# A change to a kernel

A Trainium2 kernel in raw Bass. Each change is traced through the code before it is run; then its result is given, and at the end why.

## The inputs

From the reference program:

~~~python
kernel_name = 'mk_hybrid_d2_jaxref_r8_71ad12'
~~~

The reference program's inputs, by name, type and shape:

~~~text
L0_attn_a_hidden_states: float32 [1, 2048, 128]
L0_attn_a_Wq: float32 [128, 128]
L0_attn_a_bq: float32 [128]
L0_attn_a_Wk: float32 [128, 128]
L0_attn_a_bk: float32 [128]
L0_attn_a_Wv: float32 [128, 128]
L0_attn_a_bv: float32 [128]
L0_attn_a_Wo: float32 [128, 128]
L0_attn_a_bo: float32 [128]
L0_attn_b_Wi: float32 [128, 128]
L0_attn_b_Wp: float32 [128, 128]
L0_attn_b_palette: float32 [128, 16, 16]
L0_attn_b_W1: float32 [17, 64]
L0_attn_b_b1: float32 [64]
L0_attn_b_W2: float32 [64, 64]
L0_attn_b_b2: float32 [64]
L0_attn_b_Wc: float32 [64, 2]
L0_attn_b_bc: float32 [2]
L0_attn_b_Wm: float32 [64, 1]
L0_attn_b_bm: float32 [1]
L0_attn_b_Wo: float32 [1, 128, 128]
L0_ffn_w_shared_in: float32 [128, 256]
L0_ffn_w_shared_out: float32 [128, 128]
L0_ffn_w1_shared: float32 [128, 256]
L0_ffn_w2: float32 [8, 128, 128]
L0_ffn_w_gate: float32 [128, 8]
L0_ffn_gate_bias: float32 [8]
L1_attn_a_wq: float32 [128, 128]
L1_attn_a_wk: float32 [128, 128]
L1_attn_a_wv: float32 [128, 128]
L1_attn_a_wo: float32 [128, 128]
L1_attn_b_q_w: float32 [128, 128]
L1_attn_b_k_w: float32 [128, 128]
L1_attn_b_v_w: float32 [128, 128]
L1_attn_b_o_w: float32 [128, 128]
L1_attn_b_cs_w1: float32 [32, 128]
L1_attn_b_cs_b1: float32 [32]
L1_attn_b_cs_w2: float32 [16, 32]
L1_attn_b_cs_b2: float32 [16]
L1_attn_b_decay_params: float32 [16, 8]
L1_ffn_gate_w: float32 [8, 128]
L1_ffn_expert_bias: float32 [8]
L1_ffn_w_up: float32 [8, 176, 128]
L1_ffn_w_down: float32 [8, 128, 176]
L1_ffn_shared_w_up: float32 [176, 128]
L1_ffn_shared_w_down: float32 [128, 176]
~~~

## The kernel

This version passes the check below. Parts that the changes do not touch are left out, as marked.

~~~python
from contextlib import ExitStack
import numpy as np
import concourse.bass as bass
from concourse import mybir
F32 = mybir.dt.float32
BF16 = mybir.dt.bfloat16
U32 = mybir.dt.uint32
I32 = mybir.dt.int32
ALU = mybir.AluOpType
ACT = mybir.ActivationFunctionType
AX = mybir.AxisListType.X
T = 2048
# ... lines 13 to 21 stand in the diff
GONE = -3.3e38
CAP = 10.0
SHRINK = 0.9
HU = 176 * 8
class Ev:
    every = []
    def __init__(self, nc, ctx, name, names, step=1):
        self.sem = ctx.enter_context(nc.semaphore(name))
# ... lines 30 to 33 left out
    def __call__(self, name):
        assert self.names[self.k % len(self.names)] == name, (name, self.names, self.k)
        self.k += 1
        return self.sem, self.step
    def at(self, name, c):
        return self.sem, self.step * (len(self.names) * c + self.place[name])
    def total(self):
        return self.sem, self.step * self.k
class Once:
    def __init__(self, engine):
        self.engine, self.seen = engine, {}
    def wait_ge(self, sem, val):
        if self.seen.get(id(sem), 0) < val:
            self.seen[id(sem)] = val
            self.engine.wait_ge(sem, val)
class Banks:
    def __init__(self, banks):
        self.banks, self.until, self.n, self.of = banks, [()] * len(banks), 0, {}
    def take(self, key, *until):
        k = self.n % len(self.banks)
        self.n += 1
        old, self.until[k] = self.until[k], until
        self.of[key] = self.banks[k]
        return self.banks[k], old
class Stage:
    pass
def fill(slots, n):
    k = 0
    for _ in slots:
        k += 1
        yield
    assert k <= n, (k, n)
    for _ in range(n - k):
# ... lines 67 to 74 stand in the diff
        _program(nc, t, ctx)
def _program(nc, t, ctx):
    made = [0]
    def sb(shape, dt=F32):
        made[0] += 1
        return ctx.enter_context(nc.sbuf_tensor(f"sb{made[0]}", shape, dt))
    def two(shape, dt=F32):
        return [sb(shape, dt), sb(shape, dt)]
    def one(shape, dt=F32):
        return [sb(shape, dt)] * 2
# ... lines 85 to 92 stand in the diff
    NC_ = t["cst"].shape[1]
    cst = sb([128, NC_])
    off = [0]
    def cpart(n):
        o = off[0]
        off[0] += n
# ... lines 99 to 104 stand in the diff
    w1p, w2p, wcm, b12, bcm = sb([128, 256]), sb([128, 128]), sb([128, 6]), sb([128, 2]), sb([128, 3])
    wsi, wso, wex, wga, gb = sb([128, 512]), sb([128, 128]), sb([128, 1024]), sb([128, 8]), sb([1, 8])
    lqkv, lwo = sb([128, 384]), sb([128, 128])
    rqk, rvx, rof = sb([128, 256]), sb([128, 1024]), sb([128, 1024])
# ... lines 109 to 123 left out
    wsem = {g: ctx.enter_context(nc.semaphore(f"w_{g}")) for g in [*groups, "cst", "bf"]}
    wval = {**{g: 16 * len(v) for g, v in groups.items()}, "cst": 16, "bf": 16 * 5}
    def loaded(g):
        return wsem[g], wval[g]
# ... lines 128 to 134 stand in the diff
    flg, fl = sb([128, 2 * NT]), sb([128, 2])
    FV, FP = ev("flag_V", ["sum", "is"]), ev("flag_P", ["sum"])
    def norm(s, src, xt_done, tile=lambda c: c % NT):
        s.st, s.xn, s.xt, s.src, s.xt_done = two([128, 16]), one([128, 128]), one([128, 128]), src, xt_done
        s.tile = tile
    f = Stage()
# ... lines 141 to 162 stand in the diff
    o_.G = ev("out_G", ["u0", "u1", "m0", "a0", "b0", "c0", "m1", "a1", "b1", "c1", "cl"])
    o_.P2, o_.A2 = ev("out_P2", ["T", "mm"]), ev("out_A2", ["oT", "x"])
    o_.dT, o_.pu, o_.pm, o_.oo = one([128, 128]), two([128, 512]), two([128, 512]), one([128, 256])
    Sh = sb([128, 1024])
    sl = Stage()
    sl.S, sl.V = ev("slow_S", ["q", "k", "v", "out", "back"], 16), ev("slow_V", ["o"])
    a_ = Stage()
    a_.name = "ffn0"
    a_.P = ev("ffn0_P", LN_P + ["gt", "in", "tn", "bc0", "bc1", "mm"])
    a_.A = ev("ffn0_A", LN_A + ["lg", "th", "ab", "ex", "sT", "x"])
    a_.V = ev("ffn0_V", LN_V + ["mx", "g1", "g2", "rc", "m", "ix", "cp", "a", "b", "s1", "s2", "hw0", "hw1"])
    a_.G = ev("ffn0_G", LN_G + ["ng", "p", "ad"])
# ... lines 175 to 185 left out
    p_ = Stage()
    p_.name = "pal"
    p_.P = ev("pal_P", LN_P + ["ip", "rT", "t0", "t1", "t2", "t3", "gm", "h0", "h1", "k0", "k1", "z"]
              + [f"acc{k}" for k in range(8)] + ["mm"])
    p_.A = ev("pal_A", LN_A + ["b", "q0", "q1", "it", "pt", "t0", "t1", "t2", "t3", "h0", "h1", "k0", "k1", "th",
                               "ex", "ab", "rl", "c", "x"])
    p_.V = ev("pal_V", LN_V + ["lg", "m1", "x1", "mr", "m2", "x2", "i1", "fi", "cl", "z", "mx", "rc"])
    p_.G = ev("pal_G", LN_G + ["g1", "ga", "gb", "gc", "gd", "r", "n1", "n2", "k0", "k1", "d1", "d2", "ng", "f1", "f2",
                               "u1", "wk", "u4"] + [f"pr{k}" for k in range(8)])
    p_.lP, p_.lA = ev("pal_lP", ["l"]), ev("pal_lA", ["l"])
    p_.V0, p_.G0 = ev("pal_V0", ["i", "z"]), ev("pal_G0", ["d"])
    def logit(e, c, j):
        return e.sem, j + 1 + 40 * (c // NT) + sum(i // 4 + 1 for i in range(c % NT))
    p_.cs, p_.tab, p_.dsc = ev("pal_cs", ["cs"], 16), ev("pal_tab", ["tab"], 16), ev("pal_dsc", ["dsc"], 16)
    p_.rel, p_.gat = ev("pal_rel", ["rel"] * 4, 16), ev("pal_gat", ["gat"] * 15, 16)
    norm(p_, lambda c: a_.A.at("x", f2(c)), lambda c: p_.P.at("ip", c))
    PhT, LG, GA = sb([128, T]), sb([128, T]), sb([128, 15, 128])
    PT = sb([128, 128 * 16 + 16])
    hats = sb([128, 2, 15, 16])
    p_.bb, p_.r, p_.h, p_.n, p_.it = sb([128, 512]), one([128, 256]), one([128, 256]), two([128, 16]), one([128, 128])
# ... lines 206 to 211 stand in the diff
    l_.A = ev("lin_A", LN_A + ["v1", "v2", "vv", "ex", "s0", "s1", "s2", "yT", "x"])
    l_.G = ev("lin_G", LN_G + ["one", "q", "u0", "u1", "u2", "m0", "m1", "m2", "r", "y"])
    l_.V = ev("lin_V", LN_V + ["r0", "r1", "r2", "rc"])
    norm(l_, lambda c: a_.A.at("x", f4(c)), lambda c: l_.P.at("in", c))
    l_.q, l_.S, l_.y, l_.ea = one([128, 400]), sb([128, 1152]), one([128, 432]), o_.pu[0]
# ... lines 217 to 219 left out
    b_.P = ev("ffn1_P", LN_P + ["gt", "tn", "u0", "b0", "u1", "b1", "u2", "b2", "sh", "mm"])
    b_.A = ev("ffn1_A", LN_A + ["xb", "th", "sT", "r0", "r1", "h0", "r2", "h1", "s1", "s2", "h2", "x"])
    b_.V = ev("ffn1_V", LN_V + ["m", "ix", "cp", "a", "b", "s1", "s2", "v0", "v1", "v2"])
    b_.G = ev("ffn1_G", LN_G + ["b", "p", "ad", "g1", "g2"])
# ... lines 224 to 234 left out
    d_.P = ev("dec_P", LN_P + ["qk", "cw", "v0", "v1", "mm"])
    d_.A = ev("dec_A", LN_A + ["qk", "t", "l", "x"])
    d_.V = ev("dec_V", LN_V + ["p0", "p1"] + [f"s{k}" for k in range(8)])
    d_.G = ev("dec_G", LN_G + ["l1", "l2", "c0", "q0", "c1", "q1"])
# ... lines 239 to 241 left out
    end = ev("out", ["x"], 16)
    def chain(stages):
        def of(c):
# ... lines 245 to 261 stand in the diff
                if n < NT:
                    scan(n, k, 0)
                    ahead += [g for at, g in later if at == k]
                ahead = [g for g in ahead if next(g, 0) is None]
                live = [g for g in live if next(g, 0) is None]
                if n < NT:
                    scan(n, k, 1)
                elif not live:
                    break
            n += 1
# ... lines 272 to 280 left out
    def _(e):
        w = Once(e)
        def bank(key, *until):
            b, old = bk.take(key, *until)
            for sem, val in old:
                w.wait_ge(sem, val)
            return b
        def norm(s, c):
# ... lines 289 to 292 left out
            w.wait_ge(*loaded("cst"))
            w.wait_ge(*s.A.at("xn", c))
            e.transpose(b[:, 0:128], s.xn[c % 2][:, :], ident).then_inc(*s.P("T"))
            yield
        def front(c):
            yield from norm(f, c)
            b = bank(("front", "qkv", c), f.A.at("pv", c))
            w.wait_ge(*loaded("front"))
            w.wait_ge(*f.A.at("xt", c))
            e.matmul(b[:, 0:384], f.xt[c % 2][:, :], wq[:, :], start=True, stop=False)
            e.matmul(b[:, 0:384], ones[0:1, :], bq[:, :], start=False, stop=True).then_inc(*f.P("qkv"))
            yield
            if c >= NT:
                return
# ... lines 307 to 313 stand in the diff
            e.transpose(b[:, 128:256], f.pv[c % 2][:, :], ident).then_inc(*f.P2("kv"))
            yield
        def gram(c):
            for j in range(4):
                yield
                b = bank(("gram", j, c), (g_.A.sem, 4 * c + j + 1))
                w.wait_ge(*loaded("cst"))
                w.wait_ge(g_.G.sem, 4 * c + j + 1)
# ... lines 322 to 356 stand in the diff
                    b = bank(("out", h, c), o_.A.at(f"Sh{h}", c))
                    w.wait_ge(*o_.G.at(f"u{h}", c))
                    w.wait_ge(*o_.A.at(f"Sh{h}", c - 1))
# ... lines 360 to 366 left out
            else:
                w.wait_ge(*sl.S.at("back", c - NT))
            b = bank(("out", "T", c), o_.A2.at("oT", c))
            e.transpose(b[:, 0:128], o_.oo[c % 2][:, 0:128], ident).then_inc(*o_.P2("T"))
            yield
            b = bank(("out", "mm", c), o_.A2.at("x", c))
            w.wait_ge(*loaded("out"))
            w.wait_ge(*x_in(c))
            w.wait_ge(*o_.A2.at("oT", c))
            e.matmul(b[:, 0:128], o_.oo[c % 2][:, 128:256], woT[:, :], start=True, stop=False)
            e.matmul(b[:, 0:128], ones[0:1, :], bo[:, :], start=False, stop=False)
            e.matmul(b[:, 0:128], ident, X[:, i, :], start=False, stop=True).then_inc(*o_.P2("mm"))
            yield
        def turn(s, c):
            b = bank((s.name, "tn", c), s.A.at("sT", c))
            w.wait_ge(*loaded("bf"))
# ... lines 383 to 385 left out
        def ffn0(s, number):
            def of(tile_c):
# ... lines 388 to 390 left out
                w.wait_ge(*loaded("ffn0"))
# ... lines 392 to 394 left out
                e.matmul(b[:, 0:8], ones[0:1, :], gb[:, :], start=False, stop=True).then_inc(*s.P("gt"))
# ... lines 396 to 420 left out
                e.matmul(b[:, 0:128], ident, X[:, s.tile(c), :], start=False, stop=True).then_inc(*s.P("mm"))
                yield
            return of
        def pal_(c):
# ... lines 425 to 482 left out
            for p in range(2):
                w.wait_ge(*p_.A.at(f"k{p}", c))
                hv = p_.H2[p][:, :].rearrange("p (c k) -> p c k", k=16)
                for q in range(2):
                    rows = slice(64 * p + 32 * q, 64 * p + 32 * q + 32)
# ... lines 488 to 586 left out
                e.matmul(b[:, 0:128], ident, X[:, s.tile(c), :], start=False, stop=True).then_inc(*s.P("mm"))
                yield
            return of
        def dec_(c):
# ... lines 591 to 619 left out
            x.then_inc(*d_.P("mm"))
# ... lines 621 to 624 left out
        w.wait_ge(*loaded("pal"))
        e.matmul(b[:, 0:128], pal[:, 0:128], wo2[:, :], start=True, stop=True)
        e.matmul(b[:, 128:256], pal[:, 128:256], wo2[:, :], start=True, stop=True).then_inc(*PP("pw"))
# ... lines 628 to 630 left out
        e.matmul(b[0:1, 0:1], fl[:, 0:1], ones[:, 0:1], start=True, stop=True).then_inc(*FP("sum"))
# ... lines 632 to 635 left out
    def _(e):
# ... lines 637 to 648 left out
        def front(c):
            yield from norm(f, c)
            yield
            ss = f.ss[c % 2]
            w.wait_ge(*f.G.at("z", c - 2))
            w.wait_ge(*f.A.at("sq", c))
            e.tensor_reduce(ss[:, 0:32], f.sq[:, :].rearrange("p (h d) -> p h d", d=8), AX, ALU.add).then_inc(*f.V("ss"))
            yield
            yield
# ... lines 658 to 697 stand in the diff
                ins.then_inc(loop, 1)
                e.wait_ge(loop, 1)
# ... lines 700 to 723 left out
            e.tensor_copy(sm[:, 19:20], sm[:, 18:19]).then_inc(*sl.V("o"))
# ... lines 725 to 728 left out
        def pick(s, c, key, val):
# ... lines 730 to 736 left out
            w.wait_ge(*loaded("cst"))
# ... lines 738 to 880 left out
        def dec_(c):
# ... lines 882 to 886 left out
            for h in range(2):
                if c < NT - 1:
                    w.wait_ge(*p_.P.at("k1", c + 1))
                w.wait_ge(*d_.A.at("qk", c))
                w.wait_ge(*d_.P.at(f"v{h}", c))
                e.tensor_tensor(d_.pv[h][:, :].rearrange("p (f t) -> p f t", f=4),
                                bk.of["dec", "v", h, c][:, :].rearrange("p (f t) -> p f t", f=4),
                                qk[:, 128:256].unsqueeze(1).to_broadcast([128, 4, 128]), ALU.mult).then_inc(*d_.V(f"p{h}"))
# ... lines 895 to 899 left out
            for k in range(8):
# ... lines 901 to 903 left out
                                     ALU.mult, ALU.add).then_inc(*d_.V(f"s{k}"))
                if k % 2:
# ... lines 906 to 913 stand in the diff
        w.wait_ge(*loaded("pal"))
        fast(front, gram, tile, scan)
# ... lines 916 to 920 left out
        e.tensor_scalar(flag[:, :], bk.of["flag"][0:1, 0:1], 0.0, None, ALU.is_gt).then_inc(*FV("is"))
# ... lines 922 to 925 left out
    def _(e):
        w = Once(e)
        def norm(s, c):
# ... lines 929 to 932 left out
            w.wait_ge(*s.P.at("T", c - 1))
            w.wait_ge(*s.G.at("ln", c))
            e.activation(xn[:, :], X[:, s.tile(c), :], ACT.Identity, bias=st[:, 11:12],
                         scale=st[:, 9:10]).then_inc(*s.A("xn"))
            yield
            w.wait_ge(*s.xt_done(c - 1))
            w.wait_ge(*s.P.at("T", c))
            e.activation(xt[:, :], bk.of[s.name, "T", c][:, 0:128], ACT.Copy).then_inc(*s.A("xt"))
            yield
        def add(s_P, s_A, key, c, i):
            w.wait_ge(*s_P.at("mm", c))
            e.activation(X[:, i, :], bk.of[key][:, 0:128], ACT.Copy).then_inc(*s_A("x"))
        def front(c):
            kq, ss = KQ[c % 4], f.ss[c % 2]
            yield from norm(f, c)
            b = bk.of["front", "qkv", c]
            w.wait_ge(*f.V.at("ss", c - 1))
# ... lines 950 to 956 stand in the diff
            e.activation(kq[:, :], b[:, 0:256], ACT.Copy).then_inc(*f.A("kq"))
            w.wait_ge(*f.P2.at("kv", min(c - 2, NT - 1)))
            e.activation(f.pv[c % 2][:, :], b[:, 256:384], ACT.Copy).then_inc(*f.A("pv"))
            yield
            yield
            w.wait_ge(*f.G.at("mx", c))
            e.activation(ss[:, 0:32], ss[:, 32:64], ACT.Sqrt).then_inc(*f.A("rt"))
            yield
            yield
# ... lines 966 to 1001 stand in the diff
                    at = slice(512 * h, 512 * h + 512)
                    w.wait_ge(*o_.G.at(f"m{h}", c - 1))
                    w.wait_ge(*o_.P.at(f"s{h}", c))
                    e.activation(Sh[:, at], bk.of["out", h, c][:, :], ACT.Copy).then_inc(*o_.A(f"Sh{h}"))
                    w.wait_ge(*o_.G.at(f"c{h}", c - 1))
                    w.wait_ge(*o_.A.at(f"Sh{h}", c))
                    e.activation(o_.pm[h][:, :], Sh[:, at], ACT.Square).then_inc(*o_.A(f"sq{h}"))
                    w.wait_ge(*PG.at("n100", 0))
# ... lines 1010 to 1014 left out
            w.wait_ge(*o_.P2.at("mm", c - 1))
            w.wait_ge(*o_.P2.at("T", c))
            e.activation(oo[:, 128:256], bk.of["out", "T", c][:, 0:128], ACT.Copy,
                         scale=-1.0 if c < NT else 1.0).then_inc(*o_.A2("oT"))
# ... lines 1019 to 1021 left out
        def ffn0(s, number):
            def of(tile_c):
# ... lines 1024 to 1029 left out
                e.activation(t[:, 68:76], bk.of[s.name, "gt", c][:, 0:8], ACT.Copy).then_inc(*s.A("lg"))
                w.wait_ge(*s.V.at("g2", c - 1))
                w.wait_ge(*s.P.at("in", c))
                e.activation(s.th[:, :].rearrange("p (u t) -> p u t", u=2), b3[:, :, 0, :], ACT.Tanh,
                             scale=0.5).then_inc(*s.A("th"))
                e.activation(s.ab[:, :], bk.of[s.name, "in", c][:, :], ACT.Copy).then_inc(*s.A("ab"))
# ... lines 1036 to 1047 left out
                add(s.P, s.A, (s.name, "mm", c), c, s.tile(c))
                yield
            return of
        def turn(s, c):
# ... lines 1052 to 1169 left out
        def ffn1(s, number):
            def of(tile_c):
# ... lines 1172 to 1185 left out
                for k, m in enumerate((512, 512, 384)):
# ... lines 1187 to 1189 left out
                    e.activation(s.r[k][:, 0:m], bk.of[s.name, "u", k, c][:, 0:m], ACT.Relu).then_inc(*s.A(f"r{k}"))
# ... lines 1191 to 1193 left out
                w.wait_ge(*s.P.at("mm", c - 1))
# ... lines 1195 to 1197 left out
                e.activation(sh[:, 0:128], bk.of[s.name, "sh", c][:, 0:128], ACT.Relu).then_inc(*s.A("s1"))
                e.activation(sh[0:48, 128:256], bk.of[s.name, "sh", c][0:48, 128:256], ACT.Relu).then_inc(*s.A("s2"))
# ... lines 1200 to 1202 left out
                add(s.P, s.A, (s.name, "mm", c), c, s.tile(c))
                yield
            return of
        def square(s, c, k):
            m = (512, 512, 384)[k]
            w.wait_ge(*s.P.at("mm", c - 1))
            w.wait_ge(*s.V.at(f"v{k}", c))
            e.activation(s.h[c % 2][:, 512 * k:512 * k + m], s.r[k][:, 0:m], ACT.Square).then_inc(*s.A(f"h{k}"))
        def dec_(c):
            yield from norm(d_, c)
            b = bk.of["dec", "qk", c]
            w.wait_ge(*d_.G.at("q1", c - 1))
            w.wait_ge(*d_.P.at("qk", c))
            e.activation(d_.qk[c % 2][:, :], b[:, 0:256], ACT.Copy).then_inc(*d_.A("qk"))
# ... lines 1217 to 1219 left out
            w.wait_ge(*PG.at("hb", 0))
            w.wait_ge(*d_.V.at("s7", c - 1))
            w.wait_ge(*d_.P.at("cw", c))
            e.activation(d_.l[c % 2][:, 0:128], bk.of["dec", "cw", c][:, 0:128], ACT.Tanh, bias=hb2[:, :],
                         scale=0.5).then_inc(*d_.A("l"))
# ... lines 1225 to 1230 left out
                      (ffn1(b_, f6), N_FFN1), (dec_, N_DEC), (ffn1(b_, f8), N_FFN1)])
        w.wait_ge(*PP.at("pw", 0))
        e.activation(palWo[:, :], bk.of["prep"][:, 0:256], ACT.Copy).then_inc(*PA("pw"))
# ... lines 1234 to 1240 stand in the diff
    @block.gpsimd
    def _(e):
        w = Once(e)
        def norm(s, c):
# ... lines 1245 to 1248 left out
            w.wait_ge(*loaded("cst"))
# ... lines 1250 to 1258 left out
        def front(c):
            kq, ss = KQ[c % 4], f.ss[c % 2]
            yield from norm(f, c)
            yield
            w.wait_ge(*f.V.at("ss", c))
            e.tensor_scalar(ss[:, 32:64], ss[:, 0:32], 1e-24, None, ALU.max).then_inc(*f.G("mx"))
            yield
            yield
            w.wait_ge(*f.V.at("rc", c))
            e.tensor_tensor(ss[:, 0:32], ss[:, 64:96], ss[:, 64:96], ALU.mult).then_inc(*f.G("q2"))
            w.wait_ge(*f.G.at("q2", c))
            e.tensor_tensor(ss[:, 0:32], ss[:, 0:32], ss[:, 32:64], ALU.mult).then_inc(*f.G("h2"))
            w.wait_ge(*f.G.at("h2", c))
            e.tensor_scalar(ss[:, 0:32], ss[:, 0:32], -0.5, 1.5, ALU.mult, ALU.add).then_inc(*f.G("h"))
            w.wait_ge(*f.G.at("h", c))
            e.tensor_tensor(ss[:, 64:96], ss[:, 64:96], ss[:, 0:32], ALU.mult).then_inc(*f.G("rs"))
            kv = kq[:, :].rearrange("p (h d) -> p h d", d=8)
            w.wait_ge(*f.A.at("kq", c))
            w.wait_ge(*f.G.at("rs", c))
# ... lines 1278 to 1298 stand in the diff
            if c >= NT:
                return
            kq, dT, oo = KQ[c % 4], o_.dT[c % 2], o_.oo[c % 2]
            yield
            w.wait_ge(*f.A2.at("kn", c))
            w.wait_ge(*o_.A.at("dT", c))
# ... lines 1305 to 1314 left out
            for h in range(2):
# ... lines 1316 to 1327 left out
                w.wait_ge(*o_.P2.at("T", c - 1))
# ... lines 1329 to 1383 left out
            e.tensor_scalar(h[:, 0:128], r[:, 0:128], nr[:, 4:5], 1.0, ALU.mult, ALU.mult).then_inc(*p_.G("k0"))
            e.tensor_scalar(h[:, 128:256], r[:, 128:256], nr[:, 5:6], 1.0, ALU.mult, ALU.mult).then_inc(*p_.G("k1"))
# ... lines 1386 to 1509 left out
        def dec_(c):
# ... lines 1511 to 1514 left out
            w.wait_ge(*PG.at("b2", 0))
# ... lines 1516 to 1536 left out
        e.dma_start(identb[:, :], t["cst"][:, 0:128]).then_inc(wsem["bf"], 16)
# ... lines 1538 to 1540 left out
        w.wait_ge(*loaded("dec"))
        e.tensor_scalar(hb2[:, :], cb2[:, :], 0.5, None, ALU.mult).then_inc(*PG("hb"))
        w.wait_ge(*PA.at("bt", 0))
        e.tensor_scalar(bse[:, 1:2], bse[:, 0:1], 0.05, 0.05, ALU.mult, ALU.add).then_inc(*PG("b1"))
        e.tensor_scalar(bse[:, 2:3], bse[:, 0:1], 0.55, 0.55, ALU.mult, ALU.add).then_inc(*PG("b2"))
        e.memset(n100[:, :], -CAP * CAP).then_inc(*PG("n100"))
        e.memset(PT[:, 2048:2064], 0.0).then_inc(*PG("zp"))
        e.memset(zrow[:, :], 0.0).then_inc(*PG("zr"))
# ... lines 1549 to 1553 left out
    def _(e):
        w = Once(e)
        def x_load(k, c):
            e.dma_start(X[:, 4 * k:4 * k + 4, :],
                        t["x"].rearrange("(i p) d -> p i d", p=128)[:, 4 * k:4 * k + 4, :]).then_inc(xld[k], 16)
# ... lines 1559 to 1565 stand in the diff
                w.wait_ge(*f.A.at("pv", c))
                w.wait_ge(*f.G.at("z", c))
# ... lines 1568 to 1581 stand in the diff
        def out(c):
            if c >= NT:
                i = c - NT
                src = t["qkv"][128 * i:128 * i + 128, :].rearrange("t (a h d) -> a h t d", a=3, h=16)
# ... lines 1586 to 1596 stand in the diff
            yield
        def pal_(c):
            i = c % NT
# ... lines 1600 to 1607 left out
            w.wait_ge(*p_.G.at("k1", c))
# ... lines 1609 to 1621 left out
            for q in range(4):
                e.dma_start(p_.rl[32 * q + 16:32 * q + 17, :].rearrange("a (c k) -> a c k", k=16),
                            dscr[128 * i + 32 * q:128 * i + 32 * q + 32, :].unsqueeze(0)).then_inc(*p_.rel("rel"))
# ... lines 1625 to 1636 left out
        e.dma_start(cst[:, :], t["cst"]).then_inc(wsem["cst"], 16)
        for g, parts in groups.items():
            for to, name in parts:
                e.dma_start(to[:, :], t[name]).then_inc(wsem[g], 16)
# ... lines 1641 to 1643 left out
        w.wait_ge(*PG.at("zr", 0))
# ... lines 1645 to 1652 left out
def constants():
    p = np.arange(128)
    eye = np.eye(128)
    cols = [eye, p[:, None] <= p[None, :], p[:, None] // 8 == p[None, :] // 8, (p[:, None] == 127) & (p[None, :] >= 0),
            np.where(p[None, :] <= p[:, None], 0.0, NEG)]
# ... lines 1658 to 1664 stand in the diff
    c, s = np.cos(ang), np.sin(ang)
    cs = np.concatenate([c, c, -s, s], axis=1).astype(np.float32)
    cs = np.ascontiguousarray(cs.reshape(NT, 128, 256).transpose(1, 0, 2).reshape(128, NT * 256))
    sel = (np.arange(HU)[None, :] // 176 == np.arange(24)[:, None] % 8).astype(np.float32)
    return np.ascontiguousarray(cst), cs, sel
def kernel(**inputs):
    import concourse.bacc as _bacc
    from concourse.bass_utils import run_bass_kernel_spmd as _run
    I = {k: np.asarray(v) for k, v in inputs.items()}
    nc = _bacc.Bacc("TRN2", target_bir_lowering=False, num_devices=1)
    cst, cs, sel = constants()
# ... lines 1676 to 1692 left out
    arrays = {
# ... lines 1694 to 1700 left out
        "b12": np.stack([np.tile(b("b1"), 2), np.tile(b("b2"), 2)], axis=1),
        "bcm": np.tile(np.concatenate([b("bc"), b("bm")])[None, :], (128, 1)),
# ... lines 1703 to 1707 left out
        "sel": sel, "one8": np.tile(np.eye(8, dtype=np.float32), (3, 1)),
# ... lines 1709 to 1726 left out
~~~

## The check

Each version is built for the chip and then run in the instruction-level simulator with its race detector on. The run must end, and the outputs must be finite and agree with the reference within bounds. A version can fail by a data race, a semaphore race, a deadlock, NaN or inf, wrong values, a read of memory that it has not written, or a refusal by the build. The simulator fills memory that was never written with NaN and refuses most reads of bytes that still belong to an earlier tile.

## Change 1, to the kernel above

~~~diff
--- before.py
+++ after.py
@@ -13,9 +13,13 @@
 D = 128
 NT = T // 128
 B = 8
-LW = 2 * B - 1
-STEPS = 2
-SLOTS = 128 // STEPS
+NPAIR = 64
+SLOTS = NPAIR
+HIST = 14
+LW = HIST + 1
+ROW = HIST + 4
+COMB = 8
+BIG = 3.0e38
 BETA = 0.9
 CUTS = ((0, 6), (6, 11), (11, 16))
 NEG = -3.0e38
@@ -67,8 +71,8 @@
         yield
 LN_V, LN_G, LN_A, LN_P = ["bs", "ba"], ["le", "lr", "lm", "ln"], ["xn", "xt"], ["T"]
 N_LN = 4
-N_FRONT = N_LN + 6
-N_GRAM = 9
+N_FRONT = N_LN + 7
+N_GRAM = 11
 N_OUT, N_FFN0, N_PAL, N_LIN, N_FFN1, N_DEC = 7, N_LN + 11, N_LN + 60, N_LN + 11, N_LN + 12, N_LN + 11
 def program(nc, t):
     with ExitStack() as ctx:
@@ -85,8 +89,8 @@
     def ev(name, names, step=1):
         return Ev(nc, ctx, name, names, step)
     banks = [ctx.enter_context(nc.psum_tensor(f"ps{i}", [128, 512], F32)) for i in range(8)]
-    psc, pss, pb = banks[0], banks[1], banks[2]
-    bk = Banks(banks[3:])
+    psS, psP, psD, pb = banks[0:4]
+    bk = Banks(banks[4:])
     flag = ctx.enter_context(nc.sbuf_tensor("flag", [1, 1], I32))
     loop = ctx.enter_context(nc.semaphore("loop"))
     X = sb([128, NT, 128])
@@ -99,6 +103,7 @@
         return cst[0:128, o:o + n]
     ident, triu, blk, last, neg = [cpart(128) for _ in range(5)]
     keep, iota8, mhalf, tpos, iota16, ones = cpart(16), cpart(8), cpart(2), cpart(16), cpart(16), cpart(128)
+    blk4, sign = cpart(32), cpart(1)
     wq, bq = sb([128, 384]), sb([1, 384])
     woT, bo = sb([128, 128]), sb([1, 128])
     wip, pal, wo2 = sb([128, 256]), sb([128, 256]), sb([128, 128])
@@ -128,7 +133,7 @@
     xld = [ctx.enter_context(nc.semaphore(f"x{k}")) for k in range(4)]
     def x_in(c):
         return xld[c % NT // 4], 16 * (c // NT + 1)
-    PP, PA, PV, PG = ev("prep_P", ["pw"]), ev("prep_A", ["pw", "bt"]), ev("prep_V", ["zW", "zK", "nk"]), \
+    PP, PA, PV, PG = ev("prep_P", ["pw"]), ev("prep_A", ["pw", "bt"]), ev("prep_V", ["zK", "zZ", "zD", "zP", "bP", "q1", "q2", "q3", "q4", "nk"]), \
         ev("prep_G", ["hb", "b1", "b2", "n100", "zp", "zr"])
     PD = ev("prep_D", ["zrow"], 16)
     palWo, hb2, bse, n100, negk, zrow = sb([128, 256]), sb([128, 1]), sb([128, 4]), sb([128, 1]), sb([128, 15]), sb([1, 128])
@@ -141,22 +146,34 @@
     f.name = "front"
     f.V, f.G = ev("front_V", LN_V + ["ss", "rc"]), ev("front_G", LN_G + ["mx", "q2", "h2", "h", "rs", "z"])
     f.A, f.P = ev("front_A", LN_A + ["sq", "kq", "pv", "rt"]), ev("front_P", LN_P + ["qkv"])
-    f.A2, f.P2, f.S2 = ev("front_A2", ["kT", "vT", "kn"]), ev("front_P2", ["kv"]), ev("front_S2", ["kb"] * 16, 16)
+    f.A2, f.P2 = ev("front_A2", ["kT", "kp", "k0", "k2", "v0", "v2", "z0", "z2", "kn"]), ev("front_P2", ["kv"])
+    f.V2 = ev("front_V2", ["kz"])
     f.D = ev("front_D", ["qk", "v"], 16)
     norm(f, x_in, lambda c: f.P.at("qkv", c))
     KQ = [sb([128, 256]) for _ in range(4)]
-    KB = [sb([128, 4, 128]) for _ in range(3)]
     f.sq, f.ss, f.pv = sb([128, 256]), two([128, 96]), two([128, 128])
-    KT, W, DL = sb([128, T + 16]), sb([128, T + 16]), sb([128, 512])
+    KT = [sb([128, HIST + 128]) for _ in range(3)]
+    KM, VM, KZT = [[sb(x) for _ in range(3)] for x in ([128, NPAIR, 3], [128, NPAIR, 3], [128, 512])]
+    KZ = sb([128, 16, 32])
     g_ = Stage()
     g_.G, g_.P, g_.A = ev("gram_G", ["k"] * 4), ev("gram_P", ["s"] * 4), ev("gram_A", ["ac"] * 4)
+    g_.B, g_.M = ev("gram_B", ["b"] * 4), ev("gram_M", ["k1", "v1"])
     g_.pp = two([128, 32 * LW])
-    AC = two([128, 128, LW])
+    AC = two([128, NPAIR, 3, LW])
     NB = T // B
     sc = Stage()
-    sc.clip, sc.col, sc.mask, sc.add = [ctx.enter_context(nc.semaphore(f"scan_{x}")) for x in ("clip", "col", "mask", "add")]
-    sc.o, sc.dT, sc.p, sc.mm = [ctx.enter_context(nc.semaphore(f"scan_{x}")) for x in ("o", "dT", "p", "mm")]
-    SBR, dTb = two([128, 128]), two([128, 128])
+    sc.mul, sc.run, sc.turn, sc.p, sc.mask, sc.mm, sc.add, sc.ds, sc.first, sc.q, sc.back = [
+        ctx.enter_context(nc.semaphore(f"scan_{x}"))
+        for x in ("mul", "run", "turn", "p", "mask", "mm", "add", "ds", "first", "q", "back")]
+    SB, R, DS = two([128, 32]), two([128, 32]), two([128, 128])
+    Q = sb([128, 32, 3 * ROW])
+    def at(buf, o, *dims):
+        ap = buf[:, :]
+        return bass.AP(ap.tensor, ap.offset + o, [list(ap.ap[0]), *[list(d) for d in dims]])
+    def prow(t, j):
+        return 3 * ROW * (4 * (t % 2) + j)
+    def dat(i, par):
+        return 16 + i + COMB * (ROW - 1 + 2 * ROW * par)
     o_ = Stage()
     o_.name = "out"
     o_.P, o_.A = ev("out_P", ["dT", "s0", "s1"]), ev("out_A", ["dT", "Sh0", "sq0", "fl0", "Sh1", "sq1", "fl1"])
@@ -206,6 +223,8 @@
     p_.u, p_.s, p_.csb, p_.z, p_.c = two([128, 16], U32), two([128, 160]), one([128, 256]), sb([128, 48]), sb([128, 256])
     p_.rl, p_.H1, p_.H2, p_.pr = sb([128, 512]), two([128, 512]), two([128, 512]), two([128, 512])
     table, dscr = t["table"], t["dscr"]
+    sl.q, sl.k = LG[0:16, 0:1024], LG[0:16, 1024:2048]
+    sl.v, sl.o = [x[0:16, :, :, :].rearrange("p a b c -> p (a b c)")[:, 0:1024] for x in AC]
     l_ = Stage()
     l_.name = "lin"
     l_.P = ev("lin_P", LN_P + ["in", "s0", "s1", "s2", "yT", "mm"])
@@ -245,17 +264,19 @@
             for s, n in stages:
                 yield from fill(s(c), n)
         return of
-    def fast(front, gram, tile, scan):
-        for c in (0, 1):
-            for _ in front(c):
-                pass
+    def fast(front, gram, tile, scan, first=lambda: None):
+        for _ in front(0):
+            pass
         for _ in gram(0):
             pass
+        for _ in front(1):
+            pass
+        first()
         ahead, live, n = [], [], 0
         while n < NT or live:
             if n < NT:
                 later = [(0, fill(front(n + 2), N_FRONT))] if n + 2 < NT else []
-                later += [(N_FRONT + 2, fill(gram(n + 1), N_GRAM))] if n + 1 < NT else []
+                later += [(N_FRONT + 1, fill(gram(n + 1), N_GRAM))] if n + 1 < NT else []
             if 0 < n <= NT:
                 live.append(tile(n - 1))
             for k in range(SLOTS):
@@ -307,7 +328,7 @@
             yield
             yield
             yield
-            b = bank(("front", "kv", c), f.A2.at("vT", c))
+            b = bank(("front", "kv", c), f.A2.at("z2", c))
             w.wait_ge(*f.A.at("pv", c))
             w.wait_ge(*f.G.at("z", c))
             e.transpose(b[:, 0:128], KQ[c % 4][:, 128:256], ident)
@@ -322,35 +343,36 @@
                 e.matmul(b[:, 0:32 * LW], blk, g_.pp[j % 2][:, :], start=True, stop=True).then_inc(*g_.P("s"))
                 yield
         def scan(n, k, late):
-            gb_, q = divmod(k, 4)
-            g = 16 * n + gb_
-            if g == 0 or g + 1 == NB:
+            if not late:
                 return
-            j, o = divmod(g - 1, 16)
-            rows = slice(32 * (o % 4), 32 * (o % 4) + B)
-            if q == 0 and late:
-                w.wait_ge(sc.add, g - 1)
-                w.wait_ge(sc.clip, B * g)
-                at = 128 * (j % 4) + B * o
-                e.matmul(psc[rows, 0:128], DL[:, at:at + B], ident, start=True, stop=True).then_inc(sc.o, 1)
-            if q == 1 and late:
-                w.wait_ge(*f.S2.at("kb", j))
-                w.wait_ge(sc.mask, g - 1)
-                w.wait_ge(sc.dT, g)
-                e.matmul(pss[:, 0:128], KB[j % 3][rows, o // 4, :], dTb[g % 2][rows, :], start=g == 1, stop=True,
-                         skip_group_check=True).then_inc(sc.p, 1)
-            if q == 3 and not late:
-                w.wait_ge(*f.A2.at("kT", B * (g + 1) // 128))
-                w.wait_ge(sc.add, g - 1)
-                w.wait_ge(sc.mask, g)
-                e.matmul(psc[:, 256:256 + B], SBR[g % 2][:, :], KT[:, B * (g + 1):B * (g + 2)], start=True,
-                         stop=True).then_inc(sc.mm, 1)
+            g, j = 16 * n + k // 4 - 1, k % 4
+            if g < 0 or g + 2 >= NB:
+                return
+            c, o = divmod(g, 16)
+            if j == 0:
+                w.wait_ge(*f.V2.at("kz", c))
+                w.wait_ge(sc.turn, g + 1)
+                for q in range(4):
+                    rows = slice(32 * q, 32 * q + 32)
+                    x = e.matmul(psS[rows, 0:32], KZT[c % 3][rows, 32 * o:32 * o + 32], R[g % 2][rows, :], start=g == 0,
+                                 stop=True, skip_group_check=True)
+                x.then_inc(sc.p, 1)
+            if j == 2:
+                c2, o2 = divmod(g + 2, 16)
+                w.wait_ge(*g_.M.at("k1", c2))
+                w.wait_ge(sc.mask, g + 1)
+                for q in range(4):
+                    rows = slice(32 * q, 32 * q + 32)
+                    x = e.matmul(psS[rows, 64:76], SB[g % 2][rows, :],
+                                 KM[c2 % 3][rows, 4 * o2:4 * o2 + 4, :].rearrange("p a b -> p (a b)"), start=True, stop=True,
+                                 skip_group_check=True)
+                x.then_inc(sc.mm, 1)
         def out(c):
             i = c % NT
             if c < NT:
                 b = bank(("out", "dT", c), o_.A.at("dT", c))
-                w.wait_ge(sc.clip, 128 * (c + 1))
-                e.transpose(b[:, 0:128], DL[:, 128 * (c % 4):128 * (c % 4) + 128], ident).then_inc(*o_.P("dT"))
+                w.wait_ge(sc.ds, 8 * (c + 1))
+                e.transpose(b[:, 0:128], DS[c % 2][:, :], ident).then_inc(*o_.P("dT"))
                 yield
                 yield
                 for h in range(2):
@@ -658,40 +680,76 @@
             w.wait_ge(*f.A.at("rt", c))
             e.reciprocal(ss[:, 64:96], ss[:, 0:32]).then_inc(*f.V("rc"))
             yield
+            if c >= NT:
+                return
+            yield
+            yield
+            w.wait_ge(sc.p, 16 * (c - 2))
+            w.wait_ge(*f.A2.at("z2", c))
+            e.transpose(KZT[c % 3][:, :], KZ[:, :, :].rearrange("p a b -> p (a b)")).then_inc(*f.V2("kz"))
+            yield
         def gram(c):
             yield
         def scan(n, k, late):
             if not late:
                 return
-            for s in (128 * n + 2 * k, 128 * n + 2 * k + 1):
-                g, r = divmod(s, B)
-                base = 0 < g < NB - 1
-                d = DL[:, s % 512:s % 512 + 1]
-                w.wait_ge(*f.A2.at("vT", min(n + 1, NT - 1)))
-                w.wait_ge(*o_.P.at("dT", n - 4))
-                w.wait_ge(sc.col, s)
-                e.tensor_scalar(d, W[:, s:s + 1], -1.0, 1.0, ALU.max, ALU.min).then_inc(sc.clip, 1)
-                if base and r == 5:
-                    w.wait_ge(sc.mm, g - 2)
-                    w.wait_ge(sc.p, g)
-                    e.tensor_tensor(SBR[g % 2][:, :], pss[:, 0:128], blk, ALU.mult).then_inc(sc.mask, 1)
-                if base and r == 7:
-                    at = B * (g + 1)
-                    w.wait_ge(sc.mm, g)
-                    w.wait_ge(sc.col, s)
-                    e.tensor_tensor(W[:, at:at + B], W[:, at:at + B], psc[:, 256:256 + B], ALU.add).then_inc(sc.add, 1)
-                m = min(LW - r, T - 1 - s)
-                if m > 0:
-                    if r == 7:
-                        w.wait_ge(sc.add, min(g, NB - 2))
-                    w.wait_ge(*g_.A.at("ac", n))
-                    w.wait_ge(sc.clip, s + 1)
-                    e.scalar_tensor_tensor(out=W[:, s + 1:s + 1 + m], in0=AC[n % 2][:, s - 128 * n, 0:m], scalar=d,
-                                           in1=W[:, s + 1:s + 1 + m], op0=ALU.mult, op1=ALU.add).then_inc(sc.col, 1)
+            i, j, blk_ = NPAIR * n + k, k % 4, 16 * n + k // 4
+            state = 0 < blk_ < NB - 1
+            if k == 0 and n == 0:
+                w.wait_ge(*PV.at("zP", 0))
+                w.wait_ge(*g_.M.at("v1", 0))
+                for t_ in range(2):
+                    e.tensor_copy(at(psP, prow(t_, 0) + ROW - 3, [3 * ROW, 4], [ROW, 3]),
+                                  VM[0][:, 4 * t_:4 * t_ + 4, :]).then_inc(sc.first, 1)
+            if j == 0 and state:
+                g = blk_ - 1
+                w.wait_ge(*PV.at("zD", 0))
+                w.wait_ge(sc.run, i)
+                w.wait_ge(sc.p, g - 1)
+                last_ = (k - 1) % NPAIR
+                e.transpose(R[g % 2][:, :], at(psD, dat(last_ - 15, 0), [2 * ROW * COMB, 2], [1, 16])).then_inc(sc.turn, 1)
+            if k == 0 and n:
+                w.wait_ge(sc.run, i)
+                e.tensor_copy(at(psD, dat(-8, 0), [2 * ROW * COMB, 2], [1, 8]),
+                              at(psD, dat(NPAIR - 8, 0), [2 * ROW * COMB, 2], [1, 8])).then_inc(sc.back, 1)
+            m = 4 + j
+            p = prow(blk_, j)
+            w.wait_ge(g_.B.sem, 4 * n + k // 16 + 1)
+            w.wait_ge(*PV.at("zD", 0))
+            w.wait_ge(sc.back, n)
+            w.wait_ge(sc.run, i)
+            e.tensor_tensor(at(psP, p + ROW - 3 - 2 * m, [ROW, 3], [2, m], [1, 2]),
+                            AC[n % 2][:, k, :, HIST - 2 * m:HIST].rearrange("p r (a b) -> p r a b", b=2),
+                            at(psD, dat(k - m, 0), [0, 3], [1, m], [2 * ROW * COMB, 2]), ALU.mult).then_inc(sc.mul, 1)
+            skip = ROW - 3 - 2 * m
+            w.wait_ge(sc.q, 4 * n + k // 16 + 1)
+            w.wait_ge(sc.first, 2)
+            w.wait_ge(sc.add, blk_ - 1)
+            w.wait_ge(sc.mul, i + 1)
+            e.tensor_tensor_scan(at(psD, 16 + k + COMB * skip, [COMB, 3 * ROW - skip]),
+                                 at(psP, p + skip, [1, 3 * ROW - skip]),
+                                 Q[:, i % 32, skip:3 * ROW], 0.0, ALU.subtract, ALU.min).then_inc(sc.run, 1)
+            if j == 1 and state:
+                g = blk_ - 1
+                w.wait_ge(sc.mm, g - 1)
+                w.wait_ge(sc.p, g + 1)
+                e.tensor_tensor(SB[g % 2][:, :], psS[:, 0:32], blk4, ALU.mult).then_inc(sc.mask, 1)
+            if j == 3 and state:
+                g = blk_ - 1
+                c2, o2 = divmod(g + 2, 16)
+                w.wait_ge(*g_.M.at("v1", c2))
+                w.wait_ge(sc.mm, g + 1)
+                e.tensor_tensor(at(psP, prow(g, 0) + ROW - 3, [3 * ROW, 4], [ROW, 3]), VM[c2 % 3][:, 4 * o2:4 * o2 + 4, :],
+                                psS[:, 64:76].rearrange("p (a b) -> p a b", b=3), ALU.add).then_inc(sc.add, 1)
+            if k % 8 == 7:
+                w.wait_ge(*o_.P.at("dT", n - 2))
+                w.wait_ge(sc.run, i + 1)
+                e.tensor_copy(DS[n % 2][:, 2 * k - 14:2 * k + 2].rearrange("p (a b) -> p b a", b=2),
+                              at(psD, dat(k - 7, 0), [2 * ROW * COMB, 2], [1, 8])).then_inc(sc.ds, 1)
         def slow(c):
             i = c - NT
-            q, k, v, o = W[0:16, 0:1024], W[0:16, 1024:2048], Sh[0:16, :], KT[0:16, 0:1024]
-            S, tmp, sm = KT[0:16, 1024:1088], KT[0:16, 1088:1152], KT[0:16, 1152:1184]
+            q, k, v, o = sl.q, sl.k, sl.v, sl.o
+            S, tmp, sm = Sh[0:16, 0:64], Sh[0:16, 64:128], Sh[0:16, 128:160]
             w.wait_ge(*sl.S.at("out", i - 1))
             w.wait_ge(*sl.S.at("v", i))
             def then(ins):
@@ -906,8 +964,18 @@
                     yield
         tile = chain([(out, N_OUT), (ffn0(a_, f2), N_FFN0), (pal_, N_PAL), (ffn0(a_, f4), N_FFN0), (lin, N_LIN),
                       (ffn1(b_, f6), N_FFN1), (dec_, N_DEC), (ffn1(b_, f8), N_FFN1)])
-        e.memset(W[:, T:T + 16], 0.0).then_inc(*PV("zW"))
-        e.memset(KT[:, T:T + 16], 0.0).then_inc(*PV("zK"))
+        e.memset(KT[0][:, 0:HIST], 0.0).then_inc(*PV("zK"))
+        e.memset(KZ[:, :, :], 0.0).then_inc(*PV("zZ"))
+        e.memset(psD[:, :], 0.0).then_inc(*PV("zD"))
+        e.memset(psP[:, :], 0.0).then_inc(*PV("zP"))
+        w.wait_ge(*PV.at("zP", 0))
+        e.memset(at(psP, ROW, [3 * ROW, 8]), BIG).then_inc(*PV("bP"))
+        e.memset(Q[:, :, :], BIG).then_inc(*PV("q1"))
+        w.wait_ge(*PV.at("q1", 0))
+        e.memset(Q[:, :, ROW:ROW + 1], 0.0).then_inc(*PV("q2"))
+        e.memset(Q[:, :, ROW - 2:ROW], 1.0).then_inc(*PV("q3"))
+        e.memset(Q[:, :, 3 * ROW - 2:3 * ROW], 1.0).then_inc(*PV("q4"))
+        w.wait_ge(*PV.at("q4", 0))
         w.wait_ge(*loaded("cst"))
         e.tensor_scalar(negk[:, :], keep[:, 0:15], -1.0, 3.0e38, ALU.add, ALU.mult).then_inc(*PV("nk"))
         w.wait_ge(*PV.at("nk", 0))
@@ -950,7 +1018,6 @@
             w.wait_ge(*f.P.at("qkv", c))
             e.activation(f.sq[:, :], b[:, 0:256], ACT.Square).then_inc(*f.A("sq"))
             if c < NT:
-                w.wait_ge(*f.S2.at("kb", c - 4))
                 w.wait_ge(*o_.G.at("m1", c - 4))
             else:
                 w.wait_ge(*f.D.at("v", c - NT - 2))
@@ -966,36 +1033,63 @@
             if c >= NT:
                 return
             b = bk.of["front", "kv", c]
-            at = slice(128 * c, 128 * c + 128)
+            k4 = b[:, 0:128].rearrange("p (a b) -> p a b", b=2)
+            v4 = b[:, 128:256].rearrange("p (a b) -> p a b", b=2)
+            km, vm = KM[c % 3], VM[c % 3]
+            w.wait_ge(g_.G.sem, 4 * (c - 1))
+            w.wait_ge(*PV.at("zK", 0))
             w.wait_ge(*f.P2.at("kv", c))
-            e.activation(KT[:, at], b[:, 0:128], ACT.Copy).then_inc(*f.A2("kT"))
-            e.activation(W[:, at], b[:, 128:256], ACT.Copy).then_inc(*f.A2("vT"))
+            e.activation(KT[c % 3][:, HIST:HIST + 128], b[:, 0:128], ACT.Copy).then_inc(*f.A2("kT"))
+            e.activation(KT[(c + 1) % 3][:, 0:HIST], b[:, 128 - HIST:128], ACT.Copy).then_inc(*f.A2("kp"))
+            w.wait_ge(*g_.M.at("v1", c - 3))
+            w.wait_ge(sc.mm, 16 * (c - 2) - 2)
+            e.activation(km[:, :, 0], k4[:, :, 0], ACT.Copy).then_inc(*f.A2("k0"))
+            e.activation(km[:, :, 2], k4[:, :, 1], ACT.Copy, scale=-1.0).then_inc(*f.A2("k2"))
+            yield
+            w.wait_ge(sc.add, 16 * (c - 2) - 2)
+            e.activation(vm[:, :, 0], v4[:, :, 0], ACT.Copy).then_inc(*f.A2("v0"))
+            e.activation(vm[:, :, 2], v4[:, :, 1], ACT.Copy, scale=-1.0).then_inc(*f.A2("v2"))
+            w.wait_ge(*PV.at("zZ", 0))
+            w.wait_ge(*f.V2.at("kz", c - 1))
+            for par in range(2):
+                e.activation(KZ[:, :, 16 * par + 12:16 * par + 16],
+                             b[:, 0:128].rearrange("p (a b c) -> p a b c", b=4, c=2)[:, :, :, par], ACT.Copy,
+                             scale=BETA if par else -BETA).then_inc(*f.A2(f"z{2 * par}"))
             e.activation(kq[:, 128:256], kq[:, 128:256], ACT.Copy, scale=-BETA).then_inc(*f.A2("kn"))
             yield
         def gram(c):
             for j in range(4):
                 yield
-                w.wait_ge(sc.col, 128 * (c - 1))
+                w.wait_ge(sc.run, NPAIR * (c - 1))
+                w.wait_ge(sc.q, 4 * (c - 1))
+                w.wait_ge(*g_.M.at("v1", c - 2))
                 w.wait_ge(g_.P.sem, 4 * c + j + 1)
-                e.activation(AC[c % 2][:, 32 * j:32 * j + 32, :].rearrange("p a b -> p (a b)"),
-                             bk.of["gram", j, c][:, 0:32 * LW], ACT.Copy, scale=-BETA).then_inc(*g_.A("ac"))
-                yield
+                e.activation(AC[c % 2][:, 16 * j:16 * j + 16, 0:3:2, :],
+                             bk.of["gram", j, c][:, 0:32 * LW].rearrange("p (a b c) -> p a b c", b=2, c=LW), ACT.Copy,
+                             scale=-BETA).then_inc(*g_.A("ac"))
+                yield
+        def bounds(n, m):
+            w.wait_ge(*PV.at("q4", 0))
+            w.wait_ge(sc.run, NPAIR * n + 16 * m - 16)
+            w.wait_ge(g_.A.sem, 4 * n + m + 1)
+            e.activation(Q[:, 16 * (m % 2):16 * (m % 2) + 16, 2 * ROW - 2:2 * ROW],
+                         AC[n % 2][:, 16 * m:16 * m + 16, 2, HIST:LW].to_broadcast([128, 16, 2]), ACT.Abs).then_inc(sc.q, 1)
         def scan(n, k, late):
-            g = 16 * n + k // 4
-            if g == 0 or g + 1 == NB or k % 4 or not late:
+            if not late or k % 16 != 4:
                 return
-            o = (g - 1) % 16
-            rows = slice(32 * (o % 4), 32 * (o % 4) + B)
-            w.wait_ge(sc.p, g - 2)
-            w.wait_ge(sc.o, g)
-            e.activation(dTb[g % 2][rows, :], psc[rows, 0:128], ACT.Copy).then_inc(sc.dT, 1)
+            m = k // 16
+            if m < 3:
+                bounds(n, m + 1)
+            elif n + 1 < NT:
+                bounds(n + 1, 0)
         def out(c):
             i = c % NT
             oo = o_.oo[c % 2]
             if c < NT:
                 w.wait_ge(*o_.G.at("u1", c - 1))
                 w.wait_ge(*o_.P.at("dT", c))
-                e.activation(o_.dT[c % 2][:, :], bk.of["out", "dT", c][:, 0:128], ACT.Copy).then_inc(*o_.A("dT"))
+                w.wait_ge(*loaded("cst"))
+                e.activation(o_.dT[c % 2][:, :], bk.of["out", "dT", c][:, 0:128], ACT.Copy, scale=sign).then_inc(*o_.A("dT"))
                 yield
                 yield
                 for h in range(2):
@@ -1234,7 +1328,7 @@
         w.wait_ge(*loaded("dec"))
         e.activation(bse[:, 0:1], dec[:, :], ACT.Tanh, scale=0.5).then_inc(*PA("bt"))
         w.wait_ge(*loaded("pal"))
-        fast(front, gram, tile, scan)
+        fast(front, gram, tile, scan, lambda: bounds(0, 0))
         w.wait_ge(*FV.at("is", 0))
         with e.If(e.value_load(flag[0:1, 0:1]) > 0):
             again(front, tile)
@@ -1278,21 +1372,29 @@
             e.tensor_tensor(kv, kv, ss[:, 64:96].unsqueeze(2).to_broadcast([128, 32, 8]), ALU.mult).then_inc(*f.G("z"))
             yield
         def gram(c):
-            kt0 = KT[:, :]
-            if c < NT - 1:
-                w.wait_ge(*f.A2.at("kT", c + 1))
-            else:
-                w.wait_ge(*PV.at("zK", 0))
+            km, vm, ac = KM[c % 3], VM[c % 3], AC[c % 2]
+            def middle(j):
+                rows = slice(16 * j, 16 * j + 16)
+                w.wait_ge(g_.A.sem, 4 * c + j + 1)
+                e.tensor_tensor(ac[:, rows, 1, 0:HIST], ac[:, rows, 0, 0:HIST],
+                                ac[:, rows, 2, HIST:LW].to_broadcast([128, 16, HIST]), ALU.mult).then_inc(*g_.B("b"))
+            w.wait_ge(*f.A2.at("kp", c - 1))
+            w.wait_ge(*f.A2.at("k2", c))
             for j in range(4):
-                t0 = 128 * c + 32 * j
-                k1 = KT[:, t0:t0 + 32].unsqueeze(2).to_broadcast([128, 32, LW])
-                k2 = bass.AP(kt0.tensor, kt0.offset + t0 + 1, [list(kt0.ap[0]), [1, 32], [1, LW]])
-                w.wait_ge(*f.A2.at("kT", c))
                 w.wait_ge(g_.P.sem, 4 * c + j - 1)
-                e.tensor_tensor(g_.pp[j % 2][:, :].rearrange("p (a b) -> p a b", b=LW), k2, k1,
+                e.tensor_tensor(g_.pp[j % 2][:, :].rearrange("p (a b c) -> p a b c", b=2, c=LW),
+                                at(KT[c % 3], 32 * j, [2, 16], [0, 2], [1, LW]),
+                                km[:, 16 * j:16 * j + 16, 0:3:2].unsqueeze(3).to_broadcast([128, 16, 2, LW]),
                                 ALU.mult).then_inc(*g_.G("k"))
                 yield
-                yield
+                if j:
+                    middle(j - 1)
+                yield
+            middle(3)
+            w.wait_ge(*f.A2.at("v2", c))
+            for to, name in ((km, "k1"), (vm, "v1")):
+                e.tensor_tensor(to[:, :, 1], to[:, :, 0], ac[:, :, 2, HIST], ALU.mult).then_inc(*g_.M(name))
+            yield
         def scan(n, k, late):
             pass
         def out(c):
@@ -1559,7 +1661,7 @@
         def nothing(c):
             yield
         def front(c):
-            kq, kb = KQ[c % 4], KB[c % 3]
+            kq = KQ[c % 4]
             if c >= NT:
                 i = c - NT
                 w.wait_ge(*f.D.at("v", i - 1))
@@ -1568,14 +1670,6 @@
                 e.dma_start(t["qkv"][128 * i:128 * i + 128, 0:256], kq[:, :]).then_inc(*f.D("qk"))
                 e.dma_start(t["qkv"][128 * i:128 * i + 128, 256:384], f.pv[c % 2][:, :]).then_inc(*f.D("v"))
                 return
-            for _ in range(9):
-                yield
-            w.wait_ge(*f.S2.at("kb", c - 1))
-            w.wait_ge(sc.p, 16 * (c - 2))
-            w.wait_ge(*f.A2.at("kn", c))
-            for b in range(16):
-                e.dma_start(kb[32 * (b % 4):32 * (b % 4) + B, b // 4, :],
-                            kq[B * b:B * b + B, 128:256]).then_inc(*f.S2("kb"))
             yield
         def scan(n, k, late):
             pass
@@ -1586,11 +1680,12 @@
                 w.wait_ge(*f.D.at("v", i))
                 w.wait_ge(*sl.V.at("o", i - 1))
                 w.wait_ge(*sl.S.at("back", i - 1))
-                for a, (name, to) in enumerate((("q", W[0:16, 0:1024]), ("k", W[0:16, 1024:2048]), ("v", Sh[0:16, :]))):
+                w.wait_ge(*p_.V.at("x2", c - 1))
+                for a, (name, to) in enumerate((("q", sl.q), ("k", sl.k), ("v", sl.v))):
                     e.dma_start(to.rearrange("h (t d) -> h t d", d=8), src[a]).then_inc(*sl.S(name))
                 w.wait_ge(*sl.V.at("o", i))
                 e.dma_start(t["osl"][128 * i:128 * i + 128, :].rearrange("t (h d) -> h t d", h=16),
-                            KT[0:16, 0:1024].rearrange("h (t d) -> h t d", d=8)).then_inc(*sl.S("out"))
+                            sl.o.rearrange("h (t d) -> h t d", d=8)).then_inc(*sl.S("out"))
                 w.wait_ge(*sl.S.at("out", i))
                 w.wait_ge(*o_.P2.at("T", c - 1))
                 e.dma_start(o_.oo[c % 2][:, 0:128], t["osl"][128 * i:128 * i + 128, :]).then_inc(*sl.S("back"))
@@ -1658,7 +1753,8 @@
     k = np.arange(16)
     keep = k[None, :] <= p[:, None]
     cols += [keep, np.tile(np.arange(8), (128, 1)), np.full((128, 2), -0.5),
-             128 * k[None, :] + p[:, None] + 1, np.tile(k, (128, 1)), np.ones((128, 128))]
+             128 * k[None, :] + p[:, None] + 1, np.tile(k, (128, 1)), np.ones((128, 128)),
+             p[:, None] // 8 % 4 == np.arange(32)[None, :] // 8, np.where(p[:, None] % 2 == 0, 1.0, -1.0)]
     cst = np.concatenate([np.asarray(c, np.float32) for c in cols], axis=1)
     inv = (1.0 / np.power(np.float32(10000.0), np.arange(64, dtype=np.float32) / np.float32(64))).astype(np.float32)
     ang = np.arange(T, dtype=np.float32)[:, None] * inv[None, :]
~~~

### Trace

1. Hunks in order.
- Constants: NPAIR=64, HIST=14, LW=15, ROW=18, COMB=8, BIG. SLOTS stays 64.
- Slot budgets: N_FRONT 11, N_GRAM 11.
- PSUM: `psS, psP, psD, pb = banks[0:4]`; the rotation keeps banks 4 to 7.
- `cst` gains `blk4` and `sign`; `prep_V` gains names.
- Buffers KT x3, KM, VM, KZ, KZT, Q, SB, R, DS, and wider AC. W, KB, DL, SBR and dTb are removed. New or changed semaphores are f.A2, f.V2, g_.B, g_.M and sc.*.
- `sl.*` moves to LG and AC.
- `fast` runs gram(0) before front(1) and adds `first`.
- Tensor: p and mm both target psS; the out transpose reads DS.
- Vector: KZT transpose, pair scan, back copy, DS copy, memsets.
- Scalar: KT, KM, VM, KZ, AC and `bounds` for Q.
- GpSimd: gram products and the middle row.
- Sync: the KB copies go; the slow path uses the new buffers.

2. Space. Removed bytes per partition: W and KT 16512, KB 6144, DL 2048, SBR and dTb 2048, AC 15360, in all 42112. Added: AC 23040, KT 1704, KM and VM 4608, KZT 6144, KZ 2048, Q 6912, SB and R 512, DS 1024, in all 45992. Growth is about 3.9 KB plus 132 bytes of `cst`. The total cannot be formed from the printed lines.

3. Do the psD and psP offsets stay in a bank? The largest psD position is 16+63+8*53 = 503, below 512. psP has 8 rows of 54 = 432. `dat(i,0)` is 152+i and `dat(i,1)` is 440+i. Scan k+8 at row 16 reuses position 152+k, but the window is at most 7 pairs, and the DS copy at k%8==7 takes k-7 to k first. At k=0 the back copy places pairs 56 to 63 at -8 to -1. The largest window is 7, so the ring is deep enough.

4. Does the turn read bad values? At k=4, `last_` is 3 and columns -12 to 3 are read. Only the last four pair columns meet nonzero KZ columns (12:16 and 28:32); the rest multiply zeros left by "zZ". psD was zeroed under "zD", and the scan's `min` against Q, with BIG at psP column 18 and 0 in Q column 18, restarts the chain at 0. The stale numbers are finite, so no NaN comes from this product.

5. Vector operands. The mul takes AC from SBUF and psD from PSUM; the scan takes psP and Q; the add takes VM and psS. Each has one PSUM tensor input and fp32 PSUM output. Only Vector touches psP and psD, so no second engine collides there.

6. psP contents for block t. The mul fills columns 15-2m to 14, the value sits at column 15, and columns 16 and 17 are zero. Rows for blocks 0 and 1 come from `sc.first`; block g+2 comes from `add`, written at parity g. The scan waits `sc.add >= blk_-1`: block 2 needs add(0), whose count is 1. The count matches.

7. Reuse of KM. Front(c) waits `sc.mm >= 16*(c-2)-2`. The last mm reading chunk c-3 has g+2 = 16(c-2)-1, so its count is g+1 = 16(c-2)-2, equal to the wait. VM has the same bound with sc.add. KT[(c+1)%3]'s prefix was last read by gram(c-2), count 4(c-1), which `g_.G.sem, 4 * (c - 1)` covers. AC of c-2 is guarded by `sc.run, NPAIR*(c-1)`, and its middle row by g_.M.

8. GpSimd operands. KT index peaks at 96+30+14 = 140 in a row of 142. The KM view is [16,2,15] against pp of 480 elements. Both operands are SBUF. The middle row waits `g_.A`, and k1 and v1 wait "v2", so their sources exist first.

9. Cross-engine waits on psS. p(g) waits turn g+1; mask waits p g+1; mm waits mask g+1; add waits mm g+1. Could p(g+1) meet add(g) in bank 0? Its wait is turn g+2, and that transpose stands behind add(g) in Vector's strict FIFO; the turn's own waits are only PV "zD", sc.run and sc.p. Whether the detector treats the turn's completion as covering add(g) is not settled by the printed code, though every held pair runs in that order. This stays a minor doubt.

10. Is psS[:,0:32] a true running sum? `start=g == 0` on p shows that state for g>0 must be added to the earlier one. Each p leaves the sum in PSUM, and mask copies it to SB without ever writing it back. The mm is `e.matmul(psS[rows, 64:76], ..., start=True, stop=True, skip_group_check=True)`, in the same bank and the same quadrant.

11. Trip g=0: p(0) with start=True overwrites columns 0:32 and sets their bits in quadrants 0 to 3. mask(0) reads. mm(0) with start=True writes columns 64:76. The Trainium skill's PSUM page states that a first_mm matmul clears the written bits over the whole 2 KiB bank in the quadrants it writes, leaving data alone, and sets only its own columns again. After mm(0), bits of columns 0:32 are clear in all four quadrants.

12. Trip g=1: p(1) has start=False and finds clear bits, so it overwrites. S becomes only block 1's contribution and block 0's is lost. Middle trip g=100: S holds only block 100. Last trip g=253: the same. Does any line restore the bits? No other matmul writes psS columns 0:32 between mm(g) and p(g+1). `skip_group_check=True` on both silences a check and does not change the bits. The version before kept the accumulator in `pss` and the start=True products in `psc`, two banks; that separation is gone.

13. Effect. add(g) for block g+2 then corrects with one block's state, while the short history reaches back seven pairs at most. From block 3 on, everything older is missing from the delta rule: finite numbers, different DS, hence a different dT and output for most tokens.

14. Slow path: `sl.v` and `sl.o` use 1024 of AC's 2880 elements, and LG gives q and k. The new `x2` wait guards LG. It is not needed for the finding.

15. Weighing: ring offsets, reuse waits and operand rules hold where printed. The lost accumulation is met on every schedule, from p(1) on, and raises no error on the way. The ordering doubt of step 9 is only possible. The forecast is finite, wrong outputs.

Verdict before the run: it gives wrong values (chance of passing: 27 in 100).

### Result

The version passed the check.

## Why change 1 passed

A near version failed with a data race:

~~~text
RaceCondition: Single-core race (core 0)
WRITE(sb61) without proper synchronization with prior op READ(sb61) which is Pool instruction #57, but this WRITE is only synchronized with Pool instructions through #56.
Prior Instruction I-39504 :  PL TensorTensor wait:S[gram_P]>=3 out=[dt.float32@sb72_set:[[480, 128], [1, 480]]] in=[dt.float32@sb61_set:[[142, 128], [2, 16], [0, 2], [1, 15]], dt.float32@sb63_set:[[192, 128], [3, 16], [2, 2], [0, 15]]] op=AluOpType.mult  update:S[gram_G]++1
Current Instruction I-32574 : ACT Activation out=[dt.float32@sb61_set:[[142, 128], [1, 14]]] in=[dt.float32@ps5_set+114:[[512, 128], [1, 14]], 0, 1, 0] func=ActivationFunctionType.Copy  update:S[front_A2]++1
~~~

From that version to this one:

~~~diff
--- before.py
+++ after.py
@@ -153,5 +153,5 @@
     KQ = [sb([128, 256]) for _ in range(4)]
     f.sq, f.ss, f.pv = sb([128, 256]), two([128, 96]), two([128, 128])
-    KT = two([128, HIST + 128])
+    KT = [sb([128, HIST + 128]) for _ in range(3)]
     KM, VM, KZT = [[sb(x) for _ in range(3)] for x in ([128, NPAIR, 3], [128, NPAIR, 3], [128, 512])]
     KZ = sb([128, 16, 32])
@@ -1040,6 +1040,6 @@
             w.wait_ge(*PV.at("zK", 0))
             w.wait_ge(*f.P2.at("kv", c))
-            e.activation(KT[c % 2][:, HIST:HIST + 128], b[:, 0:128], ACT.Copy).then_inc(*f.A2("kT"))
-            e.activation(KT[(c + 1) % 2][:, 0:HIST], b[:, 128 - HIST:128], ACT.Copy).then_inc(*f.A2("kp"))
+            e.activation(KT[c % 3][:, HIST:HIST + 128], b[:, 0:128], ACT.Copy).then_inc(*f.A2("kT"))
+            e.activation(KT[(c + 1) % 3][:, 0:HIST], b[:, 128 - HIST:128], ACT.Copy).then_inc(*f.A2("kp"))
             w.wait_ge(*g_.M.at("v1", c - 3))
             w.wait_ge(sc.mm, 16 * (c - 2) - 2)
@@ -1384,5 +1384,5 @@
                 w.wait_ge(g_.P.sem, 4 * c + j - 1)
                 e.tensor_tensor(g_.pp[j % 2][:, :].rearrange("p (a b c) -> p a b c", b=2, c=LW),
-                                at(KT[c % 2], 32 * j, [2, 16], [0, 2], [1, LW]),
+                                at(KT[c % 3], 32 * j, [2, 16], [0, 2], [1, LW]),
                                 km[:, 16 * j:16 * j + 16, 0:3:2].unsqueeze(3).to_broadcast([128, 16, 2, LW]),
                                 ALU.mult).then_inc(*g_.G("k"))
~~~

The place the near version shows to be fragile is the `KT` history buffer. Against the readers of `KT`, `front(c)` has only `w.wait_ge(g_.G.sem, 4 * (c - 1))`, which covers the product reads through `gram(c-2)`, and then writes the prefix for chunk c+1.

With two buffers, `front(2)` writes `KT[(2+1)%2]`, that is `KT[1]`, columns 0:14. `gram(1)` still reads `KT[1]`. The message's Pool read of sb61 waits `gram_P>=3`, which is 4c+j-1 for c=1, j=0. Its `gram_G` count becomes 5, while the writer waited for 4. This matches "only synchronized with Pool instructions through #56", the read being #57.

With three buffers, `front(2)` writes its body to `KT[2]` and its prefix to `KT[0]`. `KT[0]` was last read by `gram(0)`, and count 4 covers that. In general the prefix buffer (c+1)%3 was last read by `gram(c-2)`, count 4(c-1), exactly the wait. `gram` in turn waits for `kp` of c-1 and `k2` of c. The message names the Pool product read of `KT` and the Scalar write of the prefix. The deciding rule, a reused buffer needs a wait reaching its last reader, comes from the message and the counts in the code.

The trace in hindsight. Step 12 decided the forecast, and the forecast of steps 13 and 15, finite but wrong outputs, did not come true. Step 12 took `start=True` on `psS[rows, 64:76]` to clear the bits of columns 0:32, so that each later `p` with `start=g == 0` overwrites the state. The Trainium skill's PSUM page does say this of trn2: the whole 2 KiB bank in the written quadrants. The check passed. Page and result therefore disagree unless the loss stayed within the bounds, which step 13 assumed it could not without bounding it, or the branch on `flag` ran `again(front, tile)` and the slow path recomputed the outputs. Either the loss stayed within the bounds or the branch on `flag` ran `again(front, tile)` and the slow path recomputed the outputs; no printed run separates these. The hazard on a chip stays open, not run. The printed code alone does not refute the step; it shows only that `skip_group_check=True` was set deliberately, which proves nothing about bits.

Step 9 left a doubt that closes: the next `turn` is behind `add` in Vector's strict FIFO, and `p` waits for that `turn`. Step 7 counted the `KT` guard correctly. The passing version does have the bank sharing named in steps 10 to 12.

To carry over. When a buffer's prefix is written one chunk ahead, count its last reader against the writer's wait for the actual number of buffers. When an accumulator shares a PSUM bank with `start=True` matmuls, keep the chip's documented zero region and the simulator's verdict as separate questions.
